# A change to a kernel

A Trainium2 kernel in raw Bass. Each change is traced through the code before it is run; then its result is given, and at the end why.

## The inputs

The reference program's inputs, by name, type and shape:

~~~text
x: float32 [8, 512, 256]
ctx_1024: float32 [8, 512, 256]
L0_xattn_Wq: float32 [256, 256]
L0_xattn_bq: float32 [256]
L0_xattn_Wk: float32 [256, 256]
L0_xattn_bk: float32 [256]
L0_xattn_Wv: float32 [256, 256]
L0_xattn_bv: float32 [256]
L0_xattn_Wo: float32 [256, 256]
L0_xattn_bo: float32 [256]
L0_ffn_W1: float32 [8, 1024, 256]
L0_ffn_b1: float32 [8, 1024]
L0_ffn_W2: float32 [8, 256, 1024]
L0_ffn_b2: float32 [8, 256]
~~~

## The kernel

This version passes the check below. Parts that the changes do not touch are left out, as marked.

~~~python
from contextlib import ExitStack
import concourse.bass as bass
from concourse import mybir
F32 = mybir.dt.float32
F32R = mybir.dt.float32r
ALU = mybir.AluOpType
ACT = mybir.ActivationFunctionType
AX = mybir.AxisListType
P = 128
B = 8
S = 512
D = 256
H = 16
HD = D // H
INTER = 1024
C = S // P
F = D // P
OC = INTER // P
QUADS = H // 4
UNITS = QUADS * 16
LEAD = 28
# ... lines 22 to 25 left out
HALF = 64
KN, KS = HALF - 1, HALF
PAIRS = H // 2
NATS = 3
# ... lines 30 to 46 stand in the diff
LAST_YT_BANKS = (4, 5)
LAST_Z_BANKS = (0, 3, 7, 2)
def xattn_ffn(nc, x, ctxT, wqT, bq, wkT, bk, wvT, bv, woT, bo, w1, b1, w2T, b2, out):
    with ExitStack() as stack:
        def sb(name, shape, dt=F32):
            return stack.enter_context(nc.sbuf_tensor(name, shape, dt))
        def pb(name):
            return stack.enter_context(nc.psum_tensor(name, [P, S], F32))
        def sem(name):
            return stack.enter_context(nc.semaphore(name))
        ident = sb("ident", [P, P])
# ... lines 58 to 62 left out
        w_hi = sb("w_hi", [P, 4, F, D], F32R)
        w_lo = sb("w_lo", [P, 4, F, D], F32R)
# ... lines 65 to 69 left out
        ctx_hi = sb("ctx_hi", [P, F, S], F32R)
        ctx_lo = sb("ctx_lo", [P, F, S], F32R)
        ctx_in = sb("ctx_in", [P, F, S])
        normed = sb("normed", [P, C, D])
        normedT_hi = sb("normedT_hi", [P, F, S], F32R)
        normedT_lo = sb("normedT_lo", [P, F, S], F32R)
# ... lines 76 to 78 left out
        rstd = [sb(f"rstd{i}", [P, C]) for i in range(2)]
        shift = [sb(f"shift{i}", [P, C]) for i in range(2)]
        hi = sb("hi", [P, 2, 2, S], F32R)
        lo = sb("lo", [P, 2, 2, S], F32R)
        qs = sb("qs", [P, PAIRS, S], F32R)
# ... lines 84 to 90 stand in the diff
        even_sum = sb("even_sum", [P, S])
        pair_ctx = sb("pair_ctx", [P, S])
        odd_sum = sb("odd_sum", [P, S])
        sums = sb("sums", [P, 32])
        inv_small = sb("inv_small", [P, 32])
        inv_sum = sb("inv_sum", [P, S])
        attnT_hi = sb("attnT_hi", [P, 2, S], F32R)
        attnT_lo = sb("attnT_lo", [P, 2, S], F32R)
        y = sb("y", [P, C, D])
        w1_in = sb("w1_in", [P, OC, D])
        w2_in = sb("w2_in", [P, OC, D])
        b1_in = sb("b1_in", [P, OC])
# ... lines 103 to 109 stand in the diff
        w_in = probs[0][:, :, :].rearrange("p w (f d) -> p w f d", f=F)
        st_bank = [pb("st0"), pb("st1")]
        nat_bank = [pb(f"nat{i}") for i in range(NATS)]
        pv_bank = pb("pv")
        misc = [pb("misc0"), pb("misc1")]
# ... lines 115 to 119 left out
        ffn_loaded = sem("ffn_loaded")
# ... lines 121 to 130 left out
        act_set = sem("act_set")
        st_done = sem("st_done")
        nat_done = sem("nat_done")
        pv_done = sem("pv_done")
# ... lines 135 to 140 stand in the diff
        yT_done = sem("yT_done")
        z_done = sem("z_done")
        w21_done = sem("w21_done")
        exp_done = sem("exp_done")
        xT_ready = sem("xT_ready")
        yT_ready = sem("yT_ready")
# ... lines 147 to 151 left out
        w21_hi_ready = sem("w21_hi_ready")
        w_hi_ready = sem("w_hi_ready")
        w_ready = sem("w_ready")
        even_out = sem("even_out")
# ... lines 156 to 166 stand in the diff
        y_ready = sem("y_ready")
        out_ready = sem("out_ready")
# ... lines 169 to 172 left out
        norm_ready = [sem("xnorm_ready"), sem("ynorm_ready")]
        v_stacked = sem("v_stacked")
        attn_ready = sem("attn_ready")
        ctx_ready = sem("ctx_ready")
# ... lines 177 to 188 left out
        last_wo = sem("last_wo")
        last_y = sem("last_y")
        last_norm = sem("last_norm")
# ... lines 192 to 199 stand in the diff
            if not post and FIRST_LEAD + 2 * u < u + LEAD:
                return [(b, FIRST_LEAD + 2 * u + i) for i in range(2)]
            n = u + LEAD
# ... lines 203 to 208 stand in the diff
            if not (isinstance(value, int) and value <= 0):
                eng.wait_ge(s, value)
        def wait_apart(eng, s, value):
            wait(eng, s, value)
            if not isinstance(value, int):
                eng.sem_inc(passed[eng.engine], 1)
# ... lines 215 to 223 left out
        def _(sp):
            def load_x(b):
                sp.dma_start(x_in[:, :, :], x[b].rearrange("(p c) d -> p c d", c=C)).then_inc(x_loaded, 16)
# ... lines 227 to 236 left out
            def stack_quad(b, g):
                wait_apart(sp, st_done, UNITS * (b - 1) + 16 * g + 16)
                rows = slice(64 * (g % 2), 64 * (g % 2) + 64)
                for which, dst in ((1, ks), (0, qs)):
                    wait_apart(sp, lo_ready, 4 * b + QK_ORDER.index((which, g // 2)) + 1)
                    for s, halves in enumerate(SLOTS):
                        src = (hi, lo)[halves[which]]
# ... lines 244 to 250 stand in the diff
                             max_hi[:, :].bitcast(F32)).then_inc(max_rows, 16)
            def store_out(b, half):
                wait_apart(sp, out_ready, 2 * b + half + 1)
                sp.dma_start(out[b].rearrange("(p c) d -> p c d", c=C)[:, 2 * half:2 * half + 2, :],
                             y[:, 2 * half:2 * half + 2, :]).then_inc(stored, 16)
            def gather_sums(b, pair):
                n = 2 * b + pair
                wait_apart(sp, even_out, n + 1)
                wait_apart(sp, odd_copied, n + 1)
                wait_apart(sp, recip_ready, n)
                sp.dma_start(sums[0:64, :], even_sum[16:P:32, :]).then_inc(sums_in, 16)
                sp.dma_start(sums[64:P, :], odd_sum[0:P:32, :]).then_inc(sums_in, 16)
# ... lines 263 to 269 left out
            def spread_inverse(b, pair):
                n = 2 * b + pair
                wait_apart(sp, inv_saved, 32 * n + 32)
                wait_apart(sp, attn_ready, n)
                sp.dma_start(inv_sum[:, :],
                             inv_dram.rearrange("j t s -> (j t) s").unsqueeze(1).to_broadcast([8, HD, S]))\
# ... lines 276 to 284 stand in the diff
                    wait_apart(sp, w21_done, 2 * b)
                    wait_apart(sp, b2_part_ready, b)
                    load_ffn(b)
# ... lines 288 to 312 stand in the diff
            load_x(0)
            load_ctx(0)
            load_w(WK, wkT, const_qk)
            sp.dma_start(bqk[:, 1, :], bk).then_inc(const_qk, 16)
            load_w(WQ, wqT, const_qk)
# ... lines 318 to 341 left out
        def _(pe):
            mm = nc.tensor.matmul
            def stay_warm(n, bank):
                for _ in range(n):
                    mm(misc[bank][:, 0:P], ones[:, :], ident[:, :], start=True, stop=True)
            def nat(b, n):
                g, c, (jj, jp) = n // 16, n % 16 // 4, NAT_HEADS[n % 4]
# ... lines 349 to 357 stand in the diff
                if u % 16 == 0:
                    wait(pe, max_rows, 16 * (4 * b + g + 1))
                wait(pe, exp_done, UNITS * b + u - (2 if not prep and u >= LAST_ST + 2 else 1))
                mm(st_of(u, prep)[:, :], ks[rows, 2 * g + jj, kc * P:(kc + 1) * P], qs[rows, 2 * g + jj, :],
                   start=True, stop=True).then_inc(st_done, 1)
            def pv(b, n):
# ... lines 364 to 372 left out
                for j in range(4):
                    last = mm(pv_bank[32 * j:32 * j + 32, :], vs[:, kc, 4 * g + j, :],
                              probs[n % 2][:, j, :], start=(kc == 0), stop=(kc == 3),
                              tile_position=(0, 32 * j), skip_group_check=True)
                last.then_inc(pv_done, 1)
            def product(dst, left, right, start=True, stop=True):
                for n, (i, j) in enumerate(((0, 0), (1, 0), (0, 1))):
                    last = mm(dst, left[i], right[j], start=start and n == 0, stop=stop and n == 2)
                return last
# ... lines 382 to 402 stand in the diff
                last = product(misc[bank][:, :], halves((w_hi, w_lo), ALL, w, f, slice(m * P, (m + 1) * P)),
# ... lines 404 to 412 stand in the diff
                                   halves((w_hi, w_lo), ALL, WV, f, ALL), start=(f == 0), stop=(f == F - 1))
                if c % 2:
                    last.then_inc(v_done, 1)
# ... lines 416 to 535 stand in the diff
                            pv(b - 1, 15)
                    jobs(b, u, post, prep)
# ... lines 538 to 540 left out
            pe.wait_ge(ctx_ready, 1)
# ... lines 542 to 550 left out
            for i in (2, 3):
                for f in range(F):
                    qk(0, i, FIRST_BANKS[i], f)
            pe.wait_ge(w_ready, 3)
            for c in range(C):
                v(0, c, 6 + c // 2)
            pe.wait_ge(lo_ready, 4)
# ... lines 558 to 568 stand in the diff
            pv(LAST, 15)
            pe.wait_ge(last_comb, 1)
            pe.wait_ge(exp_done, UNITS * B)
            for c in range(C):
                last = mm(misc[LAST_SUMS_BANK][:, 8 * c:8 * c + 8], odd_sum[:, c * P:(c + 1) * P],
# ... lines 574 to 588 stand in the diff
            for c in range(C):
                wo_part(misc[LAST_WO_BANKS[c]][:, 0:D], c, 1).then_inc(last_wo, 1)
            pe.wait_ge(b2_part_ready, B)
            pe.wait_ge(w21_ready, B)
# ... lines 593 to 608 left out
        def _(act):
# ... lines 610 to 615 left out
            def xT_copy(b, f, bank):
                wait(act, xT_done, 2 * b + f + 1)
                wait(act, z_done, 2 * (b - 2))
                wait(act, qk_done, 4 * b)
                act.activation(normedT_hi[:, f, :], misc[bank][:, :], ACT.Copy).then_inc(xT_hi, 1)
            def yT_copy(b, f, bank, prep):
                wait(act, yT_done, 2 * b + f + 1)
                wait(act, qk_done, 4 * (b + 2) if prep else 0)
                wait(act, z_done, 2 * b)
                act.activation(normedT_hi[:, f, :], misc[bank][:, :], ACT.Copy).then_inc(yT_hi, 1)
# ... lines 626 to 643 left out
            def odd_quad(b, pair):
                n = 2 * b + pair
                wait(act, pv_done, 16 * b + 8 * pair + 8)
                wait(act, sums_in, 32 * n)
                act.activation(odd_sum[:, :], pv_bank[:, :], ACT.Copy).then_inc(odd_copied, 1)
            def normalise(which, b, src, c0, c1):
                wait(act, rstd_ready[which], b + 1)
                for c in range(c0, c1):
                    act.activation(normed[:, c, :], src[:, c, :], ACT.Identity, bias=shift[which][:, c:c + 1],
                                   scale=rstd[which][:, c:c + 1]).then_inc(norm_ready[which], 1)
            def b2_copy(b):
# ... lines 655 to 670 stand in the diff
                wait(act, qk_done, 4 * b)
                act.activation(ctx_hi[:, :, :], ctx_in[:, :, :], ACT.Copy).then_inc(ctx_hi_ready, 1)
            def attn_split(b, pair):
                n = 2 * b + pair
                wait(act, divided, n + 1)
                wait(act, wo_done, 2 * b)
                act.activation(attnT_hi[:, pair, :], pair_ctx[:, :], ACT.Copy).then_inc(attn_hi_ready, 1)
            def turn(b, post, prep, load):
# ... lines 679 to 685 stand in the diff
                    if prep:
                        if u == 6:
                            wait(act, xT_done, 2 * (b + 1))
# ... lines 689 to 727 stand in the diff
            act.wait_ge(dve_set, 1)
            act.wait_ge(const_qk, CONSTS_QK)
            act.activation(w_hi[:, WK], w_in[:, WK], ACT.Copy).then_inc(w_hi_ready, 1)
            ctx_split(0)
            act.activation(w_hi[:, WQ], w_in[:, WQ], ACT.Copy, scale=SCALE).then_inc(w_hi_ready, 1)
            act.activation(bqk[:, 0, :], bq_in[:, :], ACT.Copy, scale=SCALE).then_inc(act_set, 1)
# ... lines 734 to 737 left out
            xT_copy(0, 1, 3)
            hi_half(0, 1, FIRST_BANKS[1])
            act.wait_ge(const_in, CONSTS)
            act.activation(w_hi[:, WV], w_in[:, WV], ACT.Copy).then_inc(w_hi_ready, 1)
# ... lines 742 to 748 stand in the diff
            ctx_split(1)
            turns(act, turn)
            w21_copy(LAST)
            attn_split(LAST, 1)
            act.wait_ge(yT_done, 2 * LAST)
# ... lines 754 to 757 left out
        def _(dve):
            def row_max(b, n):
                g = n // 16
                wait(dve, nat_done, UNITS * b + n + 1)
# ... lines 762 to 774 stand in the diff
                    dve.bn_stats(stats[which][:, c, :], src[:, c, :]).then_inc(stat_done[which], 1)
            def aggregate(which, b):
                wait(dve, stat_done[which], 4 * b + 4)
                wait_apart(dve, norm_ready[which], 4 * b)
                for c in range(C):
                    dve.bn_aggr(mean_var[which][:, c, :], stats[which][:, c, :]).then_inc(aggr_done[which], 1)
            def lo_half(b, i, bank):
                which, m = QK_ORDER[i]
# ... lines 783 to 786 left out
            def rest(dst, src, hi_part, done):
                dve.tensor_tensor(dst, src, hi_part.bitcast(F32), ALU.subtract).then_inc(done, 1)
            def xT_rest(b, f, bank):
                wait(dve, xT_hi, 2 * b + f + 1)
                wait(dve, qk_done, 4 * b)
                wait(dve, z_done, 2 * (b - 2))
                rest(normedT_lo[:, f, :], misc[bank][:, :], normedT_hi[:, f, :], xT_ready)
            def yT_rest(b, f, bank, prep):
                wait(dve, yT_hi, 2 * b + f + 1)
                wait(dve, qk_done, 4 * (b + 2) if prep else 0)
                wait(dve, z_done, 2 * b)
                rest(normedT_lo[:, f, :], misc[bank][:, :], normedT_hi[:, f, :], yT_ready)
# ... lines 799 to 806 stand in the diff
                                         w_hi[:, w].bitcast(F32), ALU.mult, ALU.subtract).then_inc(w_ready, 1)
            def v_copy(b, half, bank):
                wait(dve, v_done, 2 * b + half + 1)
                wait(dve, v_stacked, 4 * b)
                dve.tensor_tensor(v_nat[:, 2 * half:2 * half + 2, :],
                                  misc[bank][:, :].rearrange("p (c d) -> p c d", c=2), bv_all[:, :, :].to_broadcast([P, 2, D]),
                                  ALU.add).then_inc(v_ready, 1)
            def odd_quad(b, pair):
                n = 2 * b + pair
                wait(dve, odd_copied, n + 1)
                wait(dve, even_masked, n + 1)
                wait(dve, attn_ready, n)
                dve.scalar_tensor_tensor(pair_ctx[:, :], pv_bank[:, :], half_hi[:, 0:1], even_ctx[:, :],
                                         ALU.mult, ALU.add).then_inc(odd_out, 1)
# ... lines 821 to 825 left out
            def y_half(b, half, bank):
# ... lines 827 to 833 left out
            def out_half(b, half, bank):
                wait(dve, z_done, 2 * b + half + 1)
                wait(dve, yb_ready, b + 1)
                dve.tensor_tensor(y[:, 2 * half:2 * half + 2, :],
                                  misc[bank][:, :].rearrange("p (c d) -> p c d", c=2),
# ... lines 839 to 844 stand in the diff
                    if u >= 56 and load:
                        u0, row = 56, b + 2
                    if u0 is not None:
                        if u == u0:
                            wait(dve, x_loaded, 16 * (row + 1))
                        if u in (u0, u0 + 1):
                            c = 2 * (u - u0)
# ... lines 852 to 896 stand in the diff
            dve.tensor_reduce(half_lo[:, :], halves[:, 0], AX.XY, ALU.add).then_inc(dve_set, 1)
            dve.tensor_reduce(half_hi[:, :], halves[:, 1], AX.XY, ALU.add).then_inc(dve_set, 1)
# ... lines 899 to 912 left out
            w_rest(WV)
            lo_half(0, 2, FIRST_BANKS[2])
            w_rest(WO)
            lo_half(0, 3, FIRST_BANKS[3])
# ... lines 917 to 925 stand in the diff
            dve.scalar_tensor_tensor(odd_sum[:, :], pv_bank[:, :], half_lo[:, 0:1], odd_sum[:, :],
                                     ALU.mult, ALU.add).then_inc(last_comb, 1)
            dve.wait_ge(even_masked, 2 * B)
            dve.wait_ge(attn_ready, 2 * LAST + 1)
# ... lines 930 to 967 left out
        def _(pool):
# ... lines 969 to 989 left out
            def divide(b, pair):
                n = 2 * b + pair
                wait(pool, inv_ready, 16 * n + 16)
                wait(pool, odd_out, n + 1)
                pool.tensor_tensor(pair_ctx[:, :], pair_ctx[:, :], inv_sum[:, :], ALU.mult).then_inc(divided, 1)
# ... lines 995 to 1034 left out
            def turn(b, post, prep, load):
                if not post:
                    inverse_root(0, b + 1)
# ... lines 1038 to 1055 stand in the diff
                if load:
                    inverse_root(0, b + 2)
                add_bo(b)
            pool.memset(ident[:, :], 0.0).then_inc(pool_set, 1)
# ... lines 1060 to 1109 left out
~~~

## The check

Each version is built for the chip and then run in the instruction-level simulator with its race detector on. The run must end, and the outputs must be finite and agree with the reference within bounds. A version can fail by a data race, a semaphore race, a deadlock, NaN or inf, wrong values, a read of memory that it has not written, or a refusal by the build. The simulator fills memory that was never written with NaN and refuses most reads of bytes that still belong to an earlier tile.

## Change 1, to the kernel above

~~~diff
--- before.py
+++ after.py
@@ -30,17 +30,26 @@
 LAST = B - 1
 B2_STEPS = 11
 WQ, WK, WV, WO = range(4)
-ATTN_SPLIT = 59
+ATTN_SPLIT = 58
 ST_HEADS = ((0, 0), (0, 1), (1, 0), (1, 1))
 NAT_HEADS = ((0, 1), (0, 0), (1, 1), (1, 0))
 STACKS = 2 * len(SLOTS) * 16
 QK_ORDER = ((1, 0), (1, 1), (0, 0), (0, 1))
-QK_UNITS = (8, 9, 15, 16, 17, 19, 20, 21)
 QK_BANKS = (0, 1, 0, 1)
 FIRST_BANKS = (0, 1, 4, 5)
-W21_UNITS = ((29, 31, 32, 33, 34, 35, 36, 37), (51, 53, 55, 57, 59, 60, 61, 63))
+RING = UNITS + QUADS
+STEPS = ((0, 0), (0, 1), (1, 0), (1, 1))
+K_UNITS = (4, 5, 7, 8)
+XT_UNITS = (12, 13)
+Q_UNITS = (16, 17, 19, 20)
+B2_UNIT = 22
+WO_UNITS = (24, 25, 27, 28)
+V_UNITS = (32, 33, 35, 36)
+YT_UNITS = (39, 40)
 Z_UNITS = (44, 45, 47, 48)
-HALF_UNITS = (10, 17, 20, 22)
+W21_UNITS = ({51: (0, 1), 52: (2, 3), 53: (4, 5), 55: (6, 7)},
+             {56: (0,), 57: (1, 2), 59: (3, 4), 60: (5,), 61: (6,), 63: (7,)})
+HALF_UNITS = (9, 10, 21, 22)
 LAST_ST = 42
 LAST_WO_BANKS = (4, 5, 6, 1)
 LAST_SUMS_BANK, LAST_INV_BANK = 2, 3
@@ -84,7 +93,7 @@
         ks = sb("ks", [P, PAIRS, S], F32R)
         v_nat = sb("v_nat", [P, C, D])
         vs = sb("vs", [P, C, H, 32])
-        neg_max = sb("neg_max", [P, 2, 16])
+        neg_max = sb("neg_max", [P, 2, P])
         max_hi = sb("max_hi", [16, P], F32R)
         probs = [sb(f"probs{i}", [P, 4, S]) for i in range(2)]
         even_ctx = sb("even_ctx", [P, S])
@@ -103,7 +112,6 @@
         b2_in = sb("b2_in", [1, D])
         b2_part = sb("b2_part", [P, 5, D])
         b2_all = sb("b2_all", [P, D])
-        w21_half = sb("w21_half", [P, D])
         w21_hi = sb("w21_hi", [P, F, D], F32R)
         w21_lo = sb("w21_lo", [P, F, D], F32R)
         inv_dram = nc.dram_tensor("inv_dram", (4, 2, S), F32, kind="Internal").ap()
@@ -135,6 +143,7 @@
         maxT_done = sem("maxT_done")
         xT_done = sem("xT_done")
         qk_done = sem("qk_done")
+        half_done = {job: sem(f"{job}_half_done") for job in ("k", "xT", "q", "wo", "v", "yT", "z", "w21")}
         v_done = sem("v_done")
         wo_done = sem("wo_done")
         b2_done = sem("b2_done")
@@ -156,11 +165,9 @@
         even_masked = sem("even_masked")
         odd_copied = sem("odd_copied")
         b2_ready = sem("b2_ready")
-        w21_first = sem("w21_first")
         w21_ready = sem("w21_ready")
         max_done = sem("max_done")
         lo_ready = sem("lo_ready")
-        max_ready = sem("max_ready")
         v_ready = sem("v_ready")
         odd_out = sem("odd_out")
         recip_ready = sem("recip_ready")
@@ -192,8 +199,12 @@
         last_z = sem("last_z")
         passed = {e.engine: sem(f"passed_{n}") for e, n in
                   ((nc.sync, "sp"), (nc.vector, "dve"), (nc.gpsimd, "pool"))}
-        def nat_of(n):
-            return nat_bank[n % NATS if n < UNITS - 1 else 1]
+        def at_nat(n):
+            return n + n // 16
+        def at_maxT(g):
+            return 17 * g + 16
+        def ring(at):
+            return nat_bank[at % NATS]
         def st_of(u, prep):
             return (st_bank + nat_bank)[u % 3] if not prep and u >= LAST_ST else st_bank[u % 2]
         def nats_of(b, u, post, prep):
@@ -203,6 +214,11 @@
             if n < UNITS:
                 return [(b, n)]
             return [(b + 1, n - UNITS)] if prep else []
+        def maxT_of(b, u, prep):
+            n = u + LEAD
+            if n % 16 or (n > UNITS and not prep):
+                return None
+            return (b, n // 16 - 1) if n <= UNITS else (b + 1, (n - UNITS) // 16 - 1)
         CONSTS_QK = 4 * 16
         CONSTS = 4 * 16
         def wait(eng, s, value):
@@ -244,7 +260,7 @@
                         sp.dma_start(dst[s:P:4, 2 * g:2 * g + 2, :].bitcast(F32),
                                      src[rows, which, g // 2, :].bitcast(F32)).then_inc(stacked[g], 16)
             def store_max(b, g):
-                wait_apart(sp, max_ready, 4 * b + g + 1)
+                wait_apart(sp, max_done, RING * b + at_maxT(g) + 1)
                 wait_apart(sp, st_done, UNITS * (b - 1) + 16 * g + 16)
                 dst = qs[KN:P:HALF, 2 * g:2 * g + 2, :].bitcast(F32)
                 sp.dma_start(dst.rearrange("a h (c t) -> a (h c) t", c=C),
@@ -276,9 +292,12 @@
                     .then_inc(inv_ready, 16)
             def turn(b, post, prep, load):
                 if post:
+                    stack_quad(b, 3)
                     gather_sums(b - 1, 1)
-                    stack_quad(b, 3)
                 store_max(b, 1)
+                if load:
+                    wait_apart(sp, norm_ready[0], 4 * (b + 2))
+                    load_x(b + 2)
                 if post:
                     save_inverse(b - 1, 1)
                     spread_inverse(b - 1, 1)
@@ -288,25 +307,23 @@
                 if prep:
                     stack_quad(b + 1, 0)
                 store_max(b, 2)
+                if prep:
+                    stack_quad(b + 1, 1)
+                gather_sums(b, 0)
                 if load:
-                    wait_apart(sp, norm_ready[0], 4 * (b + 2))
-                    load_x(b + 2)
                     wait_apart(sp, v_done, 2 * (b + 2))
                     wait_apart(sp, qk_done, 4 * (b + 2))
                     load_ctx(b + 2)
-                if prep:
-                    stack_quad(b + 1, 1)
-                gather_sums(b, 0)
                 store_max(b, 3)
                 save_inverse(b, 0)
+                spread_inverse(b, 0)
+                if prep:
+                    stack_quad(b + 1, 2)
                 if post:
                     store_out(b - 1, 0)
-                spread_inverse(b, 0)
-                if post:
                     store_out(b - 1, 1)
                 load_y(b)
                 if prep:
-                    stack_quad(b + 1, 2)
                     store_max(b + 1, 0)
             def load_w(which, src, done):
                 sp.dma_start(w_in[:, which], src.rearrange("(f p) d -> p f d", p=P)).then_inc(done, 16)
@@ -349,9 +366,16 @@
                 rows = slice(HALF * jp, HALF * jp + KN)
                 if n % 16 == 0:
                     wait(pe, stacked[g], STACKS * (b + 1))
-                wait(pe, max_done, UNITS * b + {0: -3, 1: 0, 2: -1, UNITS - 1: n - 1}.get(n, n - 2))
-                mm(nat_of(n)[:, :], qs[rows, 2 * g + jj, c * P:(c + 1) * P], ks[rows, 2 * g + jj, :],
+                at = at_nat(n)
+                wait(pe, max_done, RING * b + {0: -1, 1: 0, 2: -2}.get(at, at - 2))
+                mm(ring(at)[:, :], qs[rows, 2 * g + jj, c * P:(c + 1) * P], ks[rows, 2 * g + jj, :],
                    start=True, stop=True).then_inc(nat_done, 1)
+            def maxT(b, g, rows):
+                at = at_maxT(g)
+                wait(pe, max_done, RING * b + at)
+                cols = slice(rows.start, rows.stop)
+                return nc.tensor.transpose(ring(at)[:, cols],
+                                           neg_max[rows, g % 2, :], ident[rows, cols])
             def st(b, u, prep):
                 g, kc, (jj, jp) = u // 16, u % 16 // 4, ST_HEADS[u % 4]
                 rows = slice(HALF * jp, HALF * jp + KS)
@@ -382,21 +406,29 @@
             def halves(pair, *index):
                 return [t[index] for t in pair]
             ALL = slice(None)
+            TILES = (slice(0, HALF), slice(HALF, P))
+            TERMS = ((0, 0), (1, 0), (0, 1))
+            def order(phase):
+                return (0, 1) if phase == 0 else (1, 0)
+            def crossed(job, count, phase):
+                if phase == 1:
+                    wait(pe, half_done[job], count)
             def transposeT(bank, f, done):
                 for c in range(C):
                     last = nc.tensor.transpose(misc[bank][:, c * P:(c + 1) * P],
                                                normed[:, c, f * P:(f + 1) * P], ident[:, :])
                 last.then_inc(done, 1)
+            def transposed(phase, job, done):
+                for c in range(C):
+                    for t in order(phase):
+                        f, rows = t ^ phase, TILES[t]
+                        last = nc.tensor.transpose(misc[f][:, c * P + HALF * t:c * P + HALF * t + HALF],
+                                                   normed[rows, c, f * P:(f + 1) * P], ident[rows, rows])
+                        if c == C - 1:
+                            last.then_inc(done if phase else half_done[job], 1)
             def xT(b, f, bank):
                 wait(pe, norm_ready[0], 4 * b + 4)
                 transposeT(bank, f, xT_done)
-            def yT(b, f, bank):
-                wait(pe, norm_ready[1], 4 * b + 4)
-                transposeT(bank, f, yT_done)
-            def maxT(b, g, bank):
-                wait(pe, max_done, UNITS * b + 16 * g + 16)
-                nc.tensor.transpose(misc[bank][0:16, 0:P], neg_max[:, g % 2, :],
-                                    ident[:, :]).then_inc(maxT_done, 1)
             def qk(b, i, bank, f):
                 which, m = QK_ORDER[i]
                 src, w = ((normedT_hi, normedT_lo), WQ) if which == 0 else ((ctx_hi, ctx_lo), WK)
@@ -404,9 +436,31 @@
                                halves(src, ALL, f, ALL), start=(f == 0), stop=(f == F - 1))
                 if f == F - 1:
                     last.then_inc(qk_done, 1)
+            def qk_step(which, phase, f):
+                src, w = ((normedT_hi, normedT_lo), WQ) if which == 0 else ((ctx_hi, ctx_lo), WK)
+                for n, (i, j) in enumerate(TERMS):
+                    for t in order(phase):
+                        m, rows = t ^ phase, TILES[t]
+                        last = mm(misc[m][:, :], (w_hi, w_lo)[i][rows, w, f, m * P:(m + 1) * P], src[j][rows, f, :],
+                                  start=(phase == 0 and f == 0 and n == 0), stop=(phase == 1 and f == F - 1 and n == 2))
+                        if f == F - 1 and n == 2:
+                            last.then_inc(qk_done if phase else half_done["qk"[which]], 1)
+            def rows_step(job, lefts, rights, phase, s, done):
+                for f in range(F):
+                    for n, (i, j) in enumerate(TERMS):
+                        for t in order(phase):
+                            half, rows = t ^ phase, TILES[t]
+                            c = 2 * half + s
+                            last = mm(misc[half][:, s * D:(s + 1) * D], lefts[i][rows, f, c * P:(c + 1) * P],
+                                      rights[j](rows, f), start=(phase == 0 and s == 0 and f == 0 and n == 0),
+                                      stop=(phase == 1 and s == 1 and f == F - 1 and n == 2), skip_group_check=True)
+                            if s == 1 and f == F - 1 and n == 2:
+                                last.then_inc(done if phase else half_done[job], 1)
+            def weight(w):
+                return [lambda rows, f, part=part: part[rows, w, f, :] for part in (w_hi, w_lo)]
+            def merged():
+                return [lambda rows, f, part=part: part[rows, f, :] for part in (w21_hi, w21_lo)]
             def v(b, c, bank):
-                if c == 0:
-                    wait(pe, ctx_ready, b + 1)
                 for f in range(F):
                     last = product(misc[bank][:, (c % 2) * D:(c % 2 + 1) * D],
                                    halves((ctx_hi, ctx_lo), ALL, f, slice(c * P, (c + 1) * P)),
@@ -416,120 +470,104 @@
             def wo_part(dst, c, f):
                 return product(dst, halves((attnT_hi, attnT_lo), ALL, f, slice(c * P, (c + 1) * P)),
                                halves((w_hi, w_lo), ALL, WO, f, ALL), start=(f == 0), stop=(f == F - 1))
-            def wo_(b, c, bank):
-                if c == 0:
-                    wait(pe, attn_ready, 2 * b + 2)
-                for f in range(F):
-                    last = wo_part(misc[bank][:, (c % 2) * D:(c % 2 + 1) * D], c, f)
-                if c % 2:
-                    last.then_inc(wo_done, 1)
             def b2sum(b, bank):
                 wait(pe, b2_part_ready, b + 1)
                 mm(misc[bank][:, 0:D], ones[:, :], b2_part[:, 0, :], start=True, stop=True).then_inc(b2_done, 1)
             def z_part(dst, c, f, start):
                 return product(dst, halves((normedT_hi, normedT_lo), ALL, f, slice(c * P, (c + 1) * P)),
                                halves((w21_hi, w21_lo), ALL, f, ALL), start=start, stop=(f == F - 1))
-            def z(b, c, bank):
-                if c == 0:
-                    wait(pe, yT_ready, 2 * b + 2)
-                    wait(pe, w21_ready, b + 1)
-                for f in range(F):
-                    last = z_part(misc[bank][:, (c % 2) * D:(c % 2 + 1) * D], c, f, f == 0)
-                if c % 2:
-                    last.then_inc(z_done, 1)
-            def w21_part(b, n, bank):
+            def w21_part(n, bank):
                 f, o = n // OC, n % OC
-                if n == 0:
-                    wait(pe, ffn_loaded, 64 * (b + 1))
                 last = mm(misc[bank][:, 0:D], w1_in[:, o, f * P:(f + 1) * P], w2_in[:, o, :],
                           start=(o == 0), stop=(o == OC - 1))
                 if o == OC - 1:
                     last.then_inc(w21_done, 1)
+            def w21_step(phase, o):
+                for t in order(phase):
+                    f, rows = t ^ phase, TILES[t]
+                    last = mm(misc[f][:, 0:D], w1_in[rows, o, f * P:(f + 1) * P], w2_in[rows, o, :],
+                              start=(phase == 0 and o == 0), stop=(phase == 1 and o == OC - 1))
+                    if o == OC - 1:
+                        last.then_inc(w21_done if phase else half_done["w21"], 1)
             def jobs(b, u, post, prep):
-                if prep:
-                    if u == 0:
-                        wait(pe, max_ready, 4 * b + 1)
-                        wait(pe, w21_first, b + (0 if post else 1))
-                    if u in (0, 1):
-                        v(b + 1, u, 1)
-                    if u == 3:
+                if prep and u in K_UNITS:
+                    phase, f = STEPS[K_UNITS.index(u)]
+                    if u == K_UNITS[0]:
+                        wait(pe, w21_ready, b if post else 1)
+                        wait(pe, v_ready, 2 * b + 2)
+                        wait(pe, ctx_ready, b + 2)
+                    if f == 0:
+                        crossed("k", 2 * b + 2, phase)
+                    qk_step(1, phase, f)
+                if prep and u in XT_UNITS:
+                    phase = XT_UNITS.index(u)
+                    if phase == 0:
+                        wait(pe, lo_ready, 4 * b + 6)
+                        wait(pe, norm_ready[0], 4 * b + 8)
+                    crossed("xT", 2 * b + 2, phase)
+                    transposed(phase, "xT", xT_done)
+                if prep and u in Q_UNITS:
+                    phase, f = STEPS[Q_UNITS.index(u)]
+                    if u == Q_UNITS[0]:
+                        wait(pe, xT_ready, 2 * b + 4)
+                    if f == 0:
+                        crossed("q", 2 * b + 2, phase)
+                    qk_step(0, phase, f)
+                if post and u in WO_UNITS:
+                    phase, half = STEPS[WO_UNITS.index(u)]
+                    if u == WO_UNITS[0]:
+                        wait(pe, b2_ready, b)
+                        wait(pe, lo_ready, 4 * b + 8 if prep else 0)
+                        wait(pe, attn_ready, 2 * b)
+                    if half == 0:
+                        crossed("wo", 2 * b, phase)
+                    rows_step("wo", (attnT_hi, attnT_lo), weight(WO), phase, half, wo_done)
+                if prep and u in V_UNITS:
+                    phase, half = STEPS[V_UNITS.index(u)]
+                    if u == V_UNITS[0]:
+                        wait(pe, y_ready, 2 * b if post else 0)
+                        wait(pe, lo_ready, 4 * b + 8)
+                    if half == 0:
+                        crossed("v", 2 * b + 2, phase)
+                    rows_step("v", (ctx_hi, ctx_lo), weight(WV), phase, half, v_done)
+                if post and u in YT_UNITS:
+                    phase = YT_UNITS.index(u)
+                    if phase == 0:
+                        wait(pe, v_ready, 2 * b + 4 if prep else 0)
+                        wait(pe, y_ready, 2 * b)
+                        wait(pe, norm_ready[1], 4 * b)
+                    crossed("yT", 2 * b, phase)
+                    transposed(phase, "yT", yT_done)
+                if post and u in Z_UNITS:
+                    phase, half = STEPS[Z_UNITS.index(u)]
+                    if u == Z_UNITS[0]:
+                        wait(pe, yT_ready, 2 * b)
                         wait(pe, w21_ready, b)
-                    if u in (3, 4):
-                        v(b + 1, u - 1, 0)
-                if u == 7:
-                    wait(pe, max_ready, 4 * b + 1)
-                    wait(pe, v_ready, 2 * b + 3 if prep else 0)
-                    maxT(b, 1, 1)
-                if prep:
-                    if u == 11:
-                        wait(pe, max_ready, 4 * b + 2)
-                        xT(b + 1, 0, 1)
-                    if u == 12:
-                        wait(pe, lo_ready, 4 * b + 5)
-                        xT(b + 1, 1, 0)
-                    if u in QK_UNITS:
-                        i, f = QK_UNITS.index(u) // 2, QK_UNITS.index(u) % 2
-                        if u == QK_UNITS[0]:
-                            wait(pe, v_ready, 2 * b + 4)
-                        if i in (1, 2) and f == 0:
-                            wait(pe, xT_ready, 2 * b + 2 + i)
-                        if i == 3 and f == 0:
-                            wait(pe, lo_ready, 4 * b + 6)
-                        qk(b + 1, i, QK_BANKS[i], f)
-                if u == 23:
-                    wait(pe, lo_ready, 4 * b + 7 if prep else 0)
-                    wait(pe, w21_ready, b)
-                    maxT(b, 2, 0)
-                if post:
-                    if u == 24:
-                        wait(pe, lo_ready, 4 * b + 8 if prep else 0)
-                        wait(pe, max_ready, 4 * b + 2)
-                    if u in (24, 25):
-                        wo_(b - 1, u - 24, 1)
-                    if u == 27:
-                        wait(pe, max_ready, 4 * b + 3)
-                    if u in (27, 28):
-                        wo_(b - 1, u - 25, 0)
-                    if u == 31:
-                        wait(pe, y_ready, 2 * b)
-                        b2sum(b - 1, 0)
-                if post and u in W21_UNITS[0]:
-                    n = W21_UNITS[0].index(u)
-                    if n == 0:
-                        wait(pe, y_ready, 2 * b - 1)
-                    w21_part(b, n, 1)
-                if post:
-                    if u == 36:
-                        wait(pe, b2_ready, b)
-                        yT(b - 1, 0, 0)
-                    if u == 39:
-                        wait(pe, w21_first, b + 1)
-                        yT(b - 1, 1, 1)
-                if u == 40:
-                    wait(pe, yT_ready, 2 * b - 1 if post else 0)
-                    wait(pe, max_ready, 4 * b + 3)
-                    maxT(b, 3, 0)
-                if post and u in Z_UNITS:
-                    c = Z_UNITS.index(u)
-                    if c == 0:
-                        wait(pe, max_ready, 4 * b + 4)
-                    z(b - 1, c, c // 2)
-                if u in W21_UNITS[1]:
-                    n = W21_UNITS[1].index(u)
-                    if n == 0:
-                        wait(pe, out_ready, 2 * b - 1 if post else 0)
-                        wait(pe, max_ready, 4 * b + 4)
-                    w21_part(b, OC + n, 0)
-                if u == 54 and prep:
-                    wait(pe, out_ready, 2 * b if post else 0)
-                    wait(pe, w21_first, b + 1)
-                    maxT(b + 1, 0, 1)
+                    if half == 0:
+                        crossed("z", 2 * b, phase)
+                    rows_step("z", (normedT_hi, normedT_lo), merged(), phase, half, z_done)
+                for phase in range(2):
+                    for o in W21_UNITS[phase].get(u, ()) if post else ():
+                        if phase == 0 and o == 0:
+                            wait(pe, out_ready, 2 * b)
+                            wait(pe, ffn_loaded, 64 * (b + 1))
+                        if o == 0:
+                            crossed("w21", 2 * b, phase)
+                        w21_step(phase, o)
             def turn(b, post, prep, load):
                 for u in range(UNITS):
+                    turned = maxT_of(b, u, prep)
+                    if turned:
+                        maxT(*turned, TILES[1])
                     st(b, u, prep)
                     for row, n in nats_of(b, u, post, prep):
                         nat(row, n)
+                    if turned:
+                        maxT(*turned, TILES[0]).then_inc(maxT_done, 1)
                     if u % 4 == 2:
+                        if post and u == B2_UNIT:
+                            wait(pe, lo_ready, 4 * b + 7 if prep else 0)
+                            b2sum(b - 1, 0)
                         if u > 4:
                             pv(b, u // 4 - 1)
                         elif post:
@@ -558,11 +596,13 @@
             pe.wait_ge(dve_set, 5)
             pe.wait_ge(v_ready, 2)
             for n in range(FIRST_LEAD):
+                if n == 16:
+                    maxT(0, 0, slice(0, P)).then_inc(maxT_done, 1)
                 nat(0, n)
-                if n < OC:
-                    w21_part(0, n, 1)
-                if n == 17:
-                    maxT(0, 0, 0)
+                if n == 0:
+                    pe.wait_ge(ffn_loaded, 64)
+                if n < F * OC:
+                    w21_part(n, n // OC)
             pe.wait_ge(rows_set, 2)
             pe.wait_ge(ones_in, 16)
             turns(pe, turn)
@@ -574,15 +614,17 @@
                           pick[:, :, :].rearrange("p j t -> p (j t)"), start=True, stop=True)
             last.then_inc(last_sums, 1)
             pe.wait_ge(attn_ready, 2 * LAST + 1)
-            pe.wait_ge(max_done, UNITS * B)
+            pe.wait_ge(max_done, RING * B)
             pe.wait_ge(out_ready, 2 * LAST)
-            for c in range(C):
+            for c in range(C - 1):
                 wo_part(misc[LAST_WO_BANKS[c]][:, 0:D], c, 0)
             pe.wait_ge(last_recip, 1)
             for c in range(C):
                 last = mm(misc[LAST_INV_BANK][:, c * P:(c + 1) * P],
                           even_sum[:, c * P:(c + 1) * P], ident[:, :], start=True, stop=True)
             last.then_inc(last_inv, 1)
+            pe.wait_ge(w21_ready, B)
+            wo_part(misc[LAST_WO_BANKS[C - 1]][:, 0:D], C - 1, 0)
             pe.wait_ge(odd_out, 2 * B)
             stay_warm(10, 7)
             pe.wait_ge(last_attn, 1)
@@ -655,16 +697,11 @@
                 wait(act, b2_done, b + 1)
                 wait(act, yb_ready, b)
                 act.activation(b2_all[:, :], misc[0][:, 0:D], ACT.Copy).then_inc(b2_ready, 1)
-            def w21_copy_first(b):
-                wait(act, w21_done, 2 * b + 1)
-                wait(act, w21_ready, b)
-                act.activation(w21_half[:, :], misc[1][:, 0:D], ACT.Copy).then_inc(w21_first, 1)
             def w21_copy(b):
                 wait(act, z_done, 2 * b)
-                wait(act, w21_first, b + 1)
-                act.activation(w21_hi[:, 0, :], w21_half[:, :], ACT.Copy).then_inc(w21_hi_ready, 1)
                 wait(act, w21_done, 2 * b + 2)
-                act.activation(w21_hi[:, 1, :], misc[0][:, 0:D], ACT.Copy).then_inc(w21_hi_ready, 1)
+                for f in range(F):
+                    act.activation(w21_hi[:, f, :], misc[f][:, 0:D], ACT.Copy).then_inc(w21_hi_ready, 1)
             def ctx_split(b):
                 wait(act, ctx_loaded, 16 * (b + 1))
                 wait(act, v_done, 2 * b)
@@ -679,7 +716,7 @@
                 for u in range(UNITS):
                     exp(b, u, prep)
                     if post:
-                        if u == 0:
+                        if u == 0 and not (isinstance(b, int) and b == 1):
                             w21_copy(b - 1)
                         if u == 3:
                             odd_quad(b - 1, 1)
@@ -689,39 +726,34 @@
                             wait(act, yT_done, 2 * (b - 1) if post else 0)
                         if u in (6, 7):
                             normalise(0, b + 1, x_in, 2 * (u - 6), 2 * (u - 6) + 2)
-                        if u in (12, 13):
-                            f = u - 12
-                            xT_copy(b + 1, f, 1 - f)
+                        if u in (14, 15):
+                            xT_copy(b + 1, u - 14, u - 14)
                         if u in HALF_UNITS:
                             i = HALF_UNITS.index(u)
                             hi_half(b + 1, i, QK_BANKS[i])
+                    if post and u == 18:
+                        attn_split(b - 1, 1)
                     if u in (19, 51):
                         even_quad(b, u // 32)
-                    if u in (22, 54):
+                    if post and u == 23:
+                        b2_copy(b - 1)
+                    if u in (24, 54):
                         mask_even(b, u // 32)
                     if not prep and u == 57:
                         wait(act, sums_in, 32 * (2 * b + 1))
                         act.activation(odd_sum[:, :], even_sum[:, :], ACT.Copy,
                                        scale=half_hi[:, 0:1]).then_inc(last_even, 1)
+                    if u == 35:
+                        odd_quad(b, 0)
                     if post:
-                        if u == 32:
-                            b2_copy(b - 1)
-                        if u == 33:
+                        if u == 36:
                             wait(act, xT_done, 2 * (b + 2) if prep else 0)
                             wait(act, yT_done, 2 * (b - 1))
-                        if u in (33, 34):
-                            normalise(1, b - 1, y, 2 * (u - 33), 2 * (u - 33) + 2)
-                        if u == 37:
-                            yT_copy(b - 1, 0, 0, prep)
-                    if u == 35:
-                        odd_quad(b, 0)
-                    if post and u == 38:
-                        w21_copy_first(b)
-                    if post and u == 40:
-                        yT_copy(b - 1, 1, 1, prep)
-                    if post and u == 21:
-                        attn_split(b - 1, 1)
-                    if load and u == 43:
+                        if u in (36, 37):
+                            normalise(1, b - 1, y, 2 * (u - 36), 2 * (u - 36) + 2)
+                        if u in (41, 42):
+                            yT_copy(b - 1, u - 41, u - 41, prep)
+                    if load and u == 50:
                         ctx_split(b + 2)
                     if u == ATTN_SPLIT:
                         attn_split(b, 0)
@@ -742,7 +774,7 @@
             hi_half(0, 2, FIRST_BANKS[2])
             act.activation(w_hi[:, WO], w_in[:, WO], ACT.Copy).then_inc(w_hi_ready, 1)
             hi_half(0, 3, FIRST_BANKS[3])
-            w21_copy_first(0)
+            w21_copy(0)
             act.wait_ge(dve_set, 4)
             act.wait_ge(w_ready, 4)
             act.wait_ge(ctx_loaded, 32)
@@ -762,13 +794,13 @@
                 if n % 16 == 0:
                     wait(dve, maxT_done, 4 * b + g - 1)
                 jj, jp = NAT_HEADS[n % 4]
-                at = 8 * jp + 4 * jj + n % 16 // 4
-                dve.tensor_reduce(neg_max[:, g % 2, at:at + 1], nat_of(n)[:, :], AX.X, ALU.max,
+                col = 8 * jp + 4 * jj + n % 16 // 4
+                dve.tensor_reduce(neg_max[:, g % 2, col:col + 1], ring(at_nat(n))[:, :], AX.X, ALU.max,
                                   negate=True).then_inc(max_done, 1)
-            def max_halves(b, g, bank):
+            def max_row(b, g):
                 wait(dve, maxT_done, 4 * b + g + 1)
                 wait(dve, max_rows, 16 * (4 * b + g))
-                dve.tensor_copy(max_hi[:, :], misc[bank][0:16, 0:P]).then_inc(max_ready, 1)
+                dve.tensor_copy(max_hi[:, :], ring(at_maxT(g))[0:16, 0:P]).then_inc(max_done, 1)
             def statistics(which, b, src, c0, c1):
                 wait(dve, aggr_done[which], 4 * b)
                 for c in range(c0, c1):
@@ -799,8 +831,8 @@
             def w21_rest(b):
                 wait(dve, w21_hi_ready, 2 * b + 2)
                 wait(dve, z_done, 2 * b)
-                dve.tensor_tensor(w21_lo[:, 0, :], w21_half[:, :], w21_hi[:, 0, :].bitcast(F32), ALU.subtract)
-                rest(w21_lo[:, 1, :], misc[0][:, 0:D], w21_hi[:, 1, :], w21_ready)
+                dve.tensor_tensor(w21_lo[:, 0, :], misc[0][:, 0:D], w21_hi[:, 0, :].bitcast(F32), ALU.subtract)
+                rest(w21_lo[:, 1, :], misc[1][:, 0:D], w21_hi[:, 1, :], w21_ready)
             def w_rest(w):
                 wait(dve, w_hi_ready, (WK, WQ, WV, WO).index(w) + 1)
                 dve.scalar_tensor_tensor(w_lo[:, w], w_in[:, w], SCALE if w == WQ else 1.0,
@@ -839,6 +871,9 @@
                                   y[:, 2 * half:2 * half + 2, :], ALU.add).then_inc(out_ready, 1)
             def turn(b, post, prep, load):
                 for u in range(UNITS):
+                    turned = maxT_of(b, u, prep)
+                    if turned:
+                        max_row(*turned)
                     for row, n in nats_of(b, u, post, prep):
                         row_max(row, n)
                     u0, row = (0, b + 1) if not post else (None, None)
@@ -852,45 +887,35 @@
                             statistics(0, row, x_in, c, c + 2)
                         if u == u0 + 2:
                             aggregate(0, row)
+                    if post and u == 1 and not (isinstance(b, int) and b == 1):
+                        w21_rest(b - 1)
                     if post:
                         if u == 3:
                             odd_quad(b - 1, 1)
                         if u == 11:
                             invert(b - 1, 1)
-                    if prep and u in (3, 5):
-                        v_copy(b + 1, (u - 3) // 2, (5 - u) // 2)
-                    if post and u == 1:
-                        w21_rest(b - 1)
-                    if u == 8:
-                        max_halves(b, 1, 1)
-                    if prep and u in (13, 14):
-                        xT_rest(b + 1, u - 13, 14 - u)
-                    if post and u in (38, 41):
-                        f = (u - 38) // 3
-                        yT_rest(b - 1, f, f, prep)
                     if prep and u in HALF_UNITS:
                         i = HALF_UNITS.index(u)
                         lo_half(b + 1, i, QK_BANKS[i])
-                    if u == 24:
-                        max_halves(b, 2, 0)
+                    if prep and u in (14, 15):
+                        xT_rest(b + 1, u - 14, u - 14)
                     if post:
-                        if u in (26, 29):
-                            half = (u - 26) // 3
-                            y_half(b - 1, half, 1 - half)
-                        if u == 30:
+                        if u in (29, 30):
+                            y_half(b - 1, u - 29, u - 29)
+                        if u == 31:
                             aggregate(1, b - 1)
                     if u == 35:
                         odd_quad(b, 0)
-                    if u == 41:
-                        max_halves(b, 3, 0)
-                    if post and u in (46, 49):
-                        half = (u - 46) // 3
-                        out_half(b - 1, half, half)
-                    if u == 44:
+                    if prep and u in (37, 38):
+                        v_copy(b + 1, u - 37, u - 37)
+                    if post and u in (42, 43):
+                        yT_rest(b - 1, u - 42, u - 42, prep)
+                    if u == 45:
                         invert(b, 0)
-                    if u == 55 and prep:
-                        max_halves(b + 1, 0, 1)
+                    if post and u in (49, 50):
+                        out_half(b - 1, u - 49, u - 49)
             dve.memset(ones[:, :], 1.0).then_inc(dve_set, 1)
+            dve.memset(neg_max[:, :, :], 0.0)
             dve.memset(ks[:, :, :].bitcast(F32), 0.0).then_inc(dve_set, 1)
             dve.wait_ge(pool_set, 3)
             halves = ident[:, :].rearrange("p (j h d) -> p h j d", j=4, h=2)
@@ -917,9 +942,10 @@
             v_copy(0, 0, 6)
             v_copy(0, 1, 7)
             for n in range(FIRST_LEAD):
+                if n == 16:
+                    max_row(0, 0)
                 row_max(0, n)
-                if n == 18:
-                    max_halves(0, 0, 0)
+            w21_rest(0)
             turns(dve, turn)
             dve.wait_ge(pv_done, 16 * B)
             dve.wait_ge(last_even, 1)
@@ -1038,18 +1064,16 @@
                 if post:
                     v_stack(b, 3)
                     divide(b - 1, 1)
-                if prep:
-                    v_stack(b + 1, 0)
-                if post:
                     attn_rest(b - 1, 1)
                     inverse_root(1, b - 1)
                     add_b2(b - 1)
                 if prep:
+                    v_stack(b + 1, 0)
                     v_stack(b + 1, 1)
+                b2_parts(b)
+                divide(b, 0)
                 if load:
                     ctx_rest(b + 2)
-                b2_parts(b)
-                divide(b, 0)
                 attn_rest(b, 0)
                 if prep:
                     v_stack(b + 1, 2)
~~~

### Trace

1. Hunks in order. Constants: new unit tables, `RING = UNITS + QUADS` (68), crossed steps. `neg_max` widens to `[P, 2, P]`; `w21_half` goes; `half_done` semaphores arrive; `w21_first` and `max_ready` go. `at_nat`, `at_maxT`, `ring`, `maxT_of` place the max transpose in the nat banks. SP: `store_max` waits on `max_done`; turn reordered. PE: half-row steps for k, xT, q, wo, v, yT, z, w21 on `misc[0]` and `misc[1]`; `maxT` split; preamble computes all of w21. ACT and DVE: units move, `max_row` replaces `max_halves`, `neg_max` is zeroed. Pool: turn reordered.

2. Space: `neg_max` grows 128 to 1024 bytes per partition (+896); `w21_half` frees 1024. Net smaller.

3. Ring, first trips: `at_nat` gives 0..15 for n=0..15, `at_maxT(0)=16`, n=16 is 17. Bank `at % 3`. At `at=3` the wait is 1, so entry 0 has been read. At `at=19` (bank 1) the wait is 17, covering `max_row` at 16. Is the row boundary right? 68 % 3 = 2; the last users are 65 (bank 2), 66 (bank 0), 67 (bank 1). The next row's `at=0` needs 67 entries, offset -1; `at=1` needs 68, offset 0; `at=2` needs 66, offset -2. The dictionary `{0: -1, 1: 0, 2: -2}` says that.

4. `max_done` order on DVE: `max_row` is issued before `row_max` of n=16, 32, 48, 64, matching the indices. In steady state n=u+28, so u=4, 20, 36, 52 give groups 1, 2, 3 and the next row's 0. The last row skips u=52.

5. First turn: can `maxT` be early? `nats_of` returns `FIRST_LEAD + 2 * u` while that is below u+28, but `maxT_of` always uses u+28. At u=4 it waits for `max_done >= 33`, which needs nats 0..31 already issued, hence `FIRST_LEAD + 8 >= 32`. With 24 units 0..3 issue 24..31 and this closes; with 20 PE would stop forever. The value stands in left-out lines, so this place is open, not a found fault.

6. `maxT` data: rows 64..127 transpose into columns 64..127, later rows 0..63 into columns 0..63. Output partitions 0..15 hold the maxima; `max_row` reads `[0:16, 0:P]`. Columns 16..127 of `neg_max` are zeroed by `dve.memset(neg_max[:, :, :], 0.0)`, earlier on the queue that produces every `max_done`, on which PE waits. No uninitialised read.

7. Do those two row tiles collide in one bank? The Trainium skill says writes from different row tiles into one bank × quadrant collide when simultaneous. There is no semaphore between them. Issued between: `st` at u%4=0, jp=0, rows 0..63, 512 columns, then usually a nat on rows 64..126. The second transpose uses the rows `st` occupies and follows its 512 columns; the skill states matmuls start and complete in program order, so the first transpose ends no later than `st`. At u=36 of the last row no nat stands between, but `st` still does. Physically separated; whether a detector demands a semaphore is not shown. This stays the chief B risk.

8. Crossed steps: phase 0 tile t writes `misc[t]`, phase 1 writes `misc[t ^ 1]`. Each job's phase 0 gives two `half_done` increments, one per tile. Counts: k in turn 0 waits 2, turn 3 waits 8, turn 6 waits 14; wo in turn 1 waits 2, turn 7 waits 14. Both tiles are therefore finished before banks swap.

9. Accumulation flags: in `rows_step` only s=0, f=0, n=0 of phase 0 starts. s=1 finds bits clear on its columns and overwrites, the idiom the skill permits for disjoint columns. Phase 1 adds the other 64 contraction rows. `qk_step` and `w21_step` start once per bank.

10. Half order: phase 1 uses order (1, 0), so t=1 finishes half 0 first. Waits `2 * b + half + 1` in `v_copy`, `out_half` and the xT/yT copies match. q and k give `qk_done` m=0 first, matching `QK_BANKS`.

11. Bank handover on `misc`: w21 to k by `w21_ready`; k to xT by `lo_ready 4b+6`; xT to q by `xT_ready 2b+4`; q's bank 0 to b2 by `4b+7`; b2 to wo by `b2_ready` and `4b+8`; wo to v by `y_ready`; v to yT by `v_ready 2b+4`; yT to z by `yT_ready`; z to w21 by `out_ready 2b`. Every bank has its reader waited for.

12. w21 turns: row 0 is made in the preamble, `w21_part(n, n // OC)` for n=0..15, copied by `w21_copy(0)` and `w21_rest(0)`. Turn 1 skips the copy only if b is the integer 1. The body of `turns` is left out; the guard is consistent if turn 1 is peeled. Turn 2 copies row 1, turn 7 row 6, the tail row 7; `w21_ready` reaches 8.

13. Deadlock walk, middle turn: SP does `store_max(b, 1)` (u=4), load x (ACT u=7), inverse (DVE u=11), stack quad 0 (lo at u=21), `store_max(b, 2)`, needed by `st` at u=32. Pool `divide(b-1,1)` follows the inverse, ACT splits at u=18, `attn_rest` now comes at once, before wo at u=24. DVE at 31 aggregates, Pool's `inverse_root` precedes `v_stack(b+1,0)`, ACT normalises at 36, yT at 39. `load_ctx` needs `v_done`, issued by u=36, before `store_max(b, 3)`, needed at u=48. No cycle.

14. Tail: `misc[1]` still holds w21 half 1 of the last row, and `LAST_WO_BANKS[3]` is 1. The fourth `wo_part` moved behind `pe.wait_ge(w21_ready, B)`. DVE's place for that last rest is left out; nothing printed shows it waiting on `last_wo` first. `max_done` tail value is `RING * B`, 544, the true total.

15. Weighing: no certain fault in the printed lines. Open risks are the first-turn lead (D) and the paired transposes in one bank (B). The riskiest new access is the second `maxT` half, held apart by the intervening `st` on the same rows and PE's in-order completion. The forecast is a pass, with moderate confidence.

Verdict before the run: it passes the check (chance of passing: 60 in 100).

### Result

The version failed with a data race.

~~~text
PsumBankConflict: PSUM bank conflict (core 0): PE WRITE(nat0) and the earlier PE WRITE(nat0) both use PSUM bank 2, partitions 0-31, and nothing orders them: the earlier instruction is PE instruction #134 and engine PE is only synchronized with PE instructions through #133. PSUM collision: two Tensor Engine matmuls from different row tiles (stationary operands at SBUF partitions 64 and 0, tiling mode 64x128) write the same PSUM bank quadrant (partitions 0-127 and 0-127) without ordering. The PE array runs different row tiles of one tiling mode concurrently; on trn2 this is NRT error 1004 (PSUM_COLLISION) at 4 or more fp32 columns per matmul and silently wrong sums at 1-2 columns.
Prior Instruction I-821 :  PE Matmult wait:S[max_done]>=33 out=[dt.float32@nat0_set+64:[[512, 128], [1, 64]]] in=[dt.float32@ident_set+8256:[[128, 64], [1, 64]], dt.float32@neg_max_set+16512:[[256, 64], [1, 128]]] start_tensor_calc=True stop_tensor_calc=True is_transpose=True tile_size=(64, 128) tile_position=(64, 0) 
Current Instruction I-828 :  PE Matmult wait:S[max_done]>=33 out=[dt.float32@nat0_set:[[512, 128], [1, 64]]] in=[dt.float32@ident_set:[[128, 64], [1, 64]], dt.float32@neg_max_set+128:[[256, 64], [1, 128]]] start_tensor_calc=True stop_tensor_calc=True is_transpose=True tile_size=(64, 128) tile_position=(0, 0)  update:S[maxT_done]++1
~~~

## Trying a fix

The message names two halves of one max transpose, both waiting for `max_done` 33. I-821 reads `neg_max` at partition 64 and writes columns 64..127 of `nat0`; I-828 reads partition 0 and writes columns 0..63. Each covers all 128 output partitions, so disjoint columns do not separate them. The change split `maxT` over `TILES[1]` and `TILES[0]`; the second half's wait counts DVE's maxima and orders nothing after the first half, instruction #134. The `st` that step 7 relied on supplies no completion wait. The second half can wait for the first half's own increment. Group 0 of row 0 is turned whole in the preamble, so (b, g) is pair number 4b + g. The other crossed jobs already wait through `half_done`; a ninth entry does the same and keeps the half-row tiles.

~~~diff
--- before.py
+++ after.py
@@ -144,5 +144,5 @@
         xT_done = sem("xT_done")
         qk_done = sem("qk_done")
-        half_done = {job: sem(f"{job}_half_done") for job in ("k", "xT", "q", "wo", "v", "yT", "z", "w21")}
+        half_done = {job: sem(f"{job}_half_done") for job in ("k", "xT", "q", "wo", "v", "yT", "z", "w21", "maxT")}
         v_done = sem("v_done")
         wo_done = sem("wo_done")
@@ -559,9 +559,10 @@
                     turned = maxT_of(b, u, prep)
                     if turned:
-                        maxT(*turned, TILES[1])
+                        maxT(*turned, TILES[1]).then_inc(half_done["maxT"], 1)
                     st(b, u, prep)
                     for row, n in nats_of(b, u, post, prep):
                         nat(row, n)
                     if turned:
+                        crossed("maxT", 4 * turned[0] + turned[1], 1)
                         maxT(*turned, TILES[0]).then_inc(maxT_done, 1)
                     if u % 4 == 2:
~~~

The first pair raises the count to 1 for (0, 1), then 2 and 3, and (1, 0) waits for 4, so each wait is met by an earlier PE instruction and cannot deadlock. DVE's counts stay as they are. One semaphore more should fit. The run stopped early, so a later fault in the moved jobs, the first loop turn or the tail may have been hidden; that is the main risk. Chance of passing: 77 in 100.

The patched version passed the check.

The pass confirms that a completion wait between the two halves satisfies the check, and that no later fault hid behind the first; the patched version was not run on a chip. The patch cures the fault and keeps the half-row tiles. It gives up only the freedom of the second half, and of the PE instructions behind it, to start before the first has completed. A whole transpose, as the preamble makes with `slice(0, P)`, would also leave no second row tile, but it would take back the split. "One semaphore more should fit" was a guess at left-out lines; the build accepted it.

## Why change 1 failed

The Trainium skill says that different row tiles must not write one PSUM bank at the same time, and leaves the synchronisation to software. Before the change `maxT` was a single transpose over all 128 rows into a `misc` bank, so there was no second row tile to order.

Chip harm is unclear (not run): the message and the skill give error 1004 at 4 or more columns when such writes overlap, here 64, but the 512-column `st` between the halves likely keeps them apart.

The trace in hindsight. Step 7 found the exact pair and then let it go: "Physically separated; whether a detector demands a semaphore is not shown." It took issue order plus an intervening `st` on rows 0 to 63 as sufficient. In-order start and completion, together with that `st` on the second half's own rows, does make an overlap unlikely (order alone would not, since different row tiles run concurrently), but the check includes a race detector, and the skill cited there asks software for synchronisation between row tiles.

The printed code pointed the same way: `crossed` waits on `half_done` before each other job's row tiles swap banks, while `maxT` had no such wait and its first half no `then_inc`. Comparing the two shows the omission.

Step 15 consequently ranked it as a mere risk and forecast a pass. Step 5's open question is answered by the runs: the first failed past the wait for 33, and the patched version ran to its end, so the first-turn lead stops nothing. The counts in steps 3 and 8 hold on recount.

To carry over. When a matmul or transpose is split into row tiles of one tiling mode that write the same quadrant of one PSUM bank, look for a completion increment on the first tile's last instruction, or on a later matmul, and a wait that covers it before the second, or for an explicit drain between them. Matmuls merely issued between them, or a repeated wait on an older semaphore value, do not supply that order to the checker.
